# A change to a kernel

A Trainium2 kernel in raw Bass. Each change is traced through the code before it is run; then its result is given, and at the end why.

## The inputs

From the reference program:

~~~python
kernel_name = 'mk_rec_standalone_d1_rec_r8_054f4d'
~~~

The reference program's inputs, by name, type and shape:

~~~text
r_sequence_ids: int32 [1024, 200]
r_retrieved_indices: int32 [1024, 50]
L0_rec_item_embeddings: float32 [12500, 512]
L0_rec_W_rec: float32 [512, 512]
L0_rec_b_rec: float32 [512]
L0_rec_gate_W: float32 [512, 1024]
L0_rec_gate_b: float32 [512]
L0_rec_proj_W: float32 [12500, 512]
L0_rec_proj_b: float32 [12500]
~~~

## The kernel

This version passes the check below.

~~~python
from contextlib import ExitStack
import concourse.bass as bass
from concourse import mybir
ACT = mybir.ActivationFunctionType
ALU = mybir.AluOpType
AX = mybir.AxisListType
F32 = mybir.dt.float32
F32R = mybir.dt.float32r
F16 = mybir.dt.float16
BF16 = mybir.dt.bfloat16
I32 = mybir.dt.int32
P = 128
BATCH, SEQ, TOPK, ITEMS, HID = 1024, 200, 50, 12500, 512
KT = HID // P
HI = -(-ITEMS // P)
SEQ_B = SEQ - P
ROWS_B = SEQ_B + TOPK
COLS_B = 2 * HI
VALID = P
CHUNK = 256
CHUNKS = BATCH // CHUNK
BT = CHUNK // P
G = 8
GROUPS = CHUNK // G
QUAD = G // 2
E_UNITS = HI // 2
E_LOOPS, E_REST = divmod(E_UNITS, 4)
NCOL = 500
NBLK = ITEMS // NCOL
W_UNITS = 2 * NBLK
PAIRS = NBLK // 2
EARLY = GROUPS - 2 * PAIRS
assert E_REST == 1 and NBLK == 2 * PAIRS + 1 and HI % 2 == 0 and ROWS_B <= P
RAW = 4
E_PER = [sum((u + 2) % RAW == s for u in range(E_UNITS)) for s in range(RAW)]
W_PER = [sum(w % RAW == s for w in range(W_UNITS)) for s in range(RAW)]
EVEN, ODD = PAIRS + 1, PAIRS
def e_loads(c, slot, i):
    return (E_PER[slot] + W_PER[slot]) * c + i + 1
def w_loads(c, slot, i):
    return (E_PER[slot] + W_PER[slot]) * c + E_PER[slot] + i + 1
EXPONENT, LEAST, RAISED, INVERSE = 255 << 23, 15 << 23, 14 << 23, 254 << 23
STEPS = 3 * KT + 1 + 2 + 6
def build(nc, ids_a, ids_b, emb, w_rec, b_rec, w_gate, b_gate, w_proj, b_proj, out):
    out_v = out.rearrange("(c b p) n -> c p b n", b=BT, p=P)
    with ExitStack() as ctx:
        def sb(name, shape, dt):
            return ctx.enter_context(nc.sbuf_tensor(name, shape, dt))
        def sem(name):
            return ctx.enter_context(nc.semaphore(name))
        counts = sb("counts", [P, HI, 2 * CHUNK], BF16)
        raw = sb("raw", [P, RAW, 2 * HID], F32)
        e_high = sb("e_high", [P, 4, HID], F16)
        e_low = sb("e_low", [P, 4, HID], F16)
        w_high = sb("w_high", [P, 4, NCOL], F32R)
        w_low = sb("w_low", [P, 4, NCOL], F32R)
        onehot = sb("onehot", [P, 2, (2 * P + 3 * HI) * G], BF16)
        ramp = sb("ramp", [P, VALID + HI, G], BF16)
        stage_mem = sb("stage_mem", [P, KT * HID], F32)
        bias_mem = sb("bias_mem", [P, KT * CHUNK], F32)
        wrec_sb = sb("wrec_sb", [P, KT, HID], F32)
        wgate_user = sb("wgate_user", [P, KT, HID], F32)
        user = sb("user", [P, KT, CHUNK], F32)
        mix_high = sb("mix_high", [P, KT, CHUNK], F32R)
        mix_low = sb("mix_low", [P, KT, CHUNK], F32R)
        raw_ids = sb("raw_ids", [P, 2, CHUNK], I32)
        ids = sb("ids", [P, 5, CHUNK], BF16)
        mask = sb("mask", [P, 2, CHUNK], BF16)
        recip = sb("recip", [P, CHUNK], F32)
        ones = sb("ones", [P, P], BF16)
        brec_sb = sb("brec_sb", [P, KT], F32)
        bgate_sb = sb("bgate_sb", [P, KT], F32)
        row = sb("row", [P, 1], I32)
        is_hist = sb("is_hist", [P, 1], F32)
        wrap = sb("wrap", [P, 1], F32)
        retr_valid = sb("retr_valid", [P, 1], F32)
        abs_sums = sb("abs_sums", [P, HI], F32)
        exponent = sb("exponent", [P, 2], I32)
        unscale = sb("unscale", [P, HI], I32)
        scale = sb("scale", [P, HI], I32)
        scale_f, unscale_f = scale[:, :].bitcast(F32), unscale[:, :].bitcast(F32)
        def flat(t):
            return t[:, :, :].rearrange("p a b -> p (a b)")
        def by_tile(view):
            return view.rearrange("p (k b) -> p k b", k=KT)
        pooled = by_tile(flat(e_high).bitcast(F32))
        gate = by_tile(flat(e_low).bitcast(F32))
        stage = stage_mem[:, 0:2 * BT * NCOL].rearrange("p (s b n) -> p s b n", s=2, b=BT)
        wgate_retr = stage_mem[:, :].rearrange("p (k n) -> p k n", k=KT)
        bias = bias_mem[:, 0:2 * NCOL].rearrange("p (s n) -> p s n", s=2)
        retrieved = by_tile(bias_mem[:, :])
        abs_out = bias_mem[:, 0:HID].bitcast(BF16).rearrange("p (t n) -> p t n", t=2)
        place, item = user[:, 0:2, :], user[:, 2:4, :].bitcast(I32)
        acc = ctx.enter_context(nc.psum_tensor("acc", [P, 4, 512], F32))
        table = ctx.enter_context(nc.psum_tensor("table", [P, 2, QUAD, 256], F32))
        lengths = table[:, 0, 0, 0:CHUNK]
        def onehots(slot):
            lo = onehot[:, slot, 0:2 * P * G].rearrange("p (f v g) -> p f v g", f=2, g=G)
            hi = onehot[:, slot, 2 * P * G:].rearrange("p (f v g) -> p f v g", f=3, g=G)
            return lo, hi
        ids_loaded = sem("ids_loaded")
        small_loaded = sem("small_loaded")
        raw_loaded = [sem(f"raw_loaded{s}") for s in range(RAW)]
        gate_loaded = sem("gate_loaded")
        bias_loaded = [sem(f"bias_loaded{s}") for s in range(2)]
        stored = [sem(f"stored{s}") for s in range(2)]
        ramps_ready = sem("ramps_ready")
        dve_step = sem("dve_step")
        ids_ready = sem("ids_ready")
        lengths_ready = sem("lengths_ready")
        abs_ready = sem("abs_ready")
        scale_ready = sem("scale_ready")
        onehot_ready = sem("onehot_ready")
        table_ready = sem("table_ready")
        table_taken = sem("table_taken")
        e_high_ready = sem("e_high_ready")
        e_low_ready = sem("e_low_ready")
        e_used = sem("e_used")
        pooled_ready = sem("pooled_ready")
        retr_ready = sem("retr_ready")
        user_done = sem("user_done")
        user_ready = sem("user_ready")
        gate_done = sem("gate_done")
        gate_ready = sem("gate_ready")
        mix_ready = sem("mix_ready")
        w_high_ready = sem("w_high_ready")
        w_low_ready = sem("w_low_ready")
        w_used = sem("w_used")
        logits_taken = sem("logits_taken")
        block = ctx.enter_context(nc.Block())
        @block.sync
        def _(sp):
            def load_ids(c):
                if not isinstance(c, int) or c > 0:
                    sp.wait_ge(ids_ready, c)
                for n, src in enumerate((ids_a, ids_b)):
                    sp.dma_start(raw_ids[:, n, :], src[:, bass.ds(c * CHUNK, CHUNK)]).then_inc(ids_loaded, 16)
            def load_e(u, slot):
                sp.dma_start(raw[:, slot, :], emb[bass.ds(u, 1)].rearrange("a p n -> p (a n)"))\
                    .then_inc(raw_loaded[slot], 16)
            def load_w(w, slot):
                sp.dma_start(raw[:, slot, 0:2 * NCOL], w_proj[bass.ds(w, 1)].rearrange("a p n -> p (a n)"))\
                    .then_inc(raw_loaded[slot], 16)
            def load_bias(n, slot):
                sp.dma_start(bias[:, slot, :], b_proj[bass.ds(n, 1), :].broadcast_to([P, NCOL]))\
                    .then_inc(bias_loaded[slot], 16)
            def store(c, n, slot):
                sp.wait_ge(logits_taken, NBLK * c + n + 1)
                sp.dma_start(out_v[c, :, :, bass.ds(n * NCOL, NCOL)], stage[:, slot, :, :])\
                    .then_inc(stored[slot], 16)
            def first_embeddings(c):
                for j in range(RAW):
                    if not isinstance(c, int) or c > 0:
                        sp.wait_ge(w_low_ready, 2 * W_UNITS * (c - 1) + 2 * (W_UNITS - 3 + j))
                    load_e(j, (j + 2) % RAW)
            def other_embeddings(c):
                with sp.Fori(1, E_LOOPS) as i:
                    for j in range(RAW):
                        sp.wait_ge(e_low_ready, HI * c + 2 * (4 * i + j - 3))
                        load_e(4 * i + j, (j + 2) % RAW)
                sp.wait_ge(e_low_ready, HI * c + 2 * (E_UNITS - 4))
                load_e(E_UNITS - 1, (E_UNITS + 1) % RAW)
            def load_gate(c):
                again = not isinstance(c, int) or c > 0
                if again:
                    sp.wait_ge(gate_done, KT * c)
                sp.dma_start(wgate_user[:, 0:2, :], w_gate[:, 0:2, :]).then_inc(gate_loaded, 16)
                if again:
                    sp.wait_ge(stored[0], 16 * EVEN * c)
                sp.dma_start(wgate_user[:, 2:4, :], w_gate[:, 2:4, :]).then_inc(gate_loaded, 16)
                if again:
                    sp.wait_ge(stored[1], 16 * ODD * c)
                sp.dma_start(wgate_retr, w_gate[:, KT:2 * KT, :]).then_inc(gate_loaded, 16)
            def first_projection(c):
                for j in range(RAW):
                    sp.wait_ge(e_low_ready, HI * c + min(2 * (E_UNITS - 2 + j), HI))
                    load_w(j, j)
            def logits(c):
                def load_block(i, b):
                    for h in range(2):
                        sp.wait_ge(w_low_ready, 2 * W_UNITS * c + 2 * (4 * i + 2 * b + h - 3))
                        load_w(4 * i + 2 * b + h, 2 * b + h)
                load_block(1, 0)
                sp.wait_ge(mix_ready, KT * (c + 1))
                load_bias(0, 0)
                load_bias(1, 1)
                with sp.Fori(1, PAIRS) as i:
                    for b in range(2):
                        load_block(i + b, 1 - b)
                        store(c, 2 * i - 2 + b, b)
                        load_bias(2 * i + b, b)
                store(c, NBLK - 3, 0)
                load_bias(NBLK - 1, 0)
            def last_stores(c):
                store(c, NBLK - 2, 1)
                store(c, NBLK - 1, 0)
            def turn(c, more):
                logits(c - 1)
                first_embeddings(c)
                last_stores(c - 1)
                if more:
                    load_ids(c + 1)
                other_embeddings(c)
                load_gate(c)
                first_projection(c)
            load_ids(0)
            first_embeddings(0)
            sp.dma_start(wrec_sb[:, :, :], w_rec).then_inc(small_loaded, 16)
            sp.dma_start(brec_sb[:, :], b_rec).then_inc(small_loaded, 16)
            sp.dma_start(bgate_sb[:, :], b_gate).then_inc(small_loaded, 16)
            load_ids(1)
            other_embeddings(0)
            load_gate(0)
            first_projection(0)
            with sp.Fori(1, CHUNKS - 1) as c:
                turn(c, True)
            turn(CHUNKS - 1, False)
            logits(CHUNKS - 1)
            last_stores(CHUNKS - 1)
            sp.wait_ge(stored[0], 16 * EVEN * CHUNKS)
            sp.wait_ge(stored[1], 16 * ODD * CHUNKS)
        @block.gpsimd
        def _(pool):
            nc.gpsimd.iota(row[:, :], pattern=[[0, 1]], base=0, channel_multiplier=1).then_inc(ramps_ready, 1)
            nc.gpsimd.iota(ramp[:, :, :], pattern=[[1, VALID + HI], [0, G]], base=0, channel_multiplier=0,
                           allow_small_or_imprecise_dtypes=True).then_inc(ramps_ready, 1)
            nc.gpsimd.memset(ones[:, :], 1.0).then_inc(ramps_ready, 1)
        @block.scalar
        def _(act):
            def abs_unit(i, j):
                slot = (j + 2) % RAW
                act.wait_ge(raw_loaded[slot], 16 * e_loads(0, slot, i + j // 4))
                for t in range(2):
                    tile = 8 * i + 2 * j + t
                    if not isinstance(tile, int) or tile >= 2:
                        act.wait_ge(abs_ready, tile - 1)
                    nc.scalar.activation(abs_out[:, t, :], raw[:, slot, t * HID:(t + 1) * HID], ACT.Abs,
                                         accum_out=abs_sums[:, bass.ds(tile, 1)]).then_inc(abs_ready, 1)
            def take_tables(c, g):
                for q in range(2):
                    act.wait_ge(table_ready, 2 * (GROUPS * c + g) + q + 1)
                    to = counts[:, :, :].rearrange("p h (w b) -> p w h b", w=2)
                    nc.scalar.activation(
                        to[:, :, :, bass.ds(g * G + q * QUAD, QUAD)],
                        table[:, q, :, 0:COLS_B].rearrange("p b (w h) -> p w h b", w=2),
                        ACT.Copy).then_inc(table_taken, 1)
            def high_e(c, i, j, wait_used):
                slot = (j + 2) % RAW
                act.wait_ge(raw_loaded[slot], 16 * e_loads(c, slot, i))
                for t in range(2):
                    tile = 8 * i + 2 * j + t
                    if wait_used or j >= 2:
                        act.wait_ge(e_used, HI * c + tile - 3)
                    nc.scalar.activation(e_high[:, (2 * j + t) % 4, :], raw[:, slot, t * HID:(t + 1) * HID],
                                         ACT.Copy, scale=scale_f[:, bass.ds(tile, 1)]).then_inc(e_high_ready, 1)
            def sums(c, first):
                def unit(i, j, wait_used=True):
                    if first:
                        abs_unit(i, j + 1)
                        act.wait_ge(scale_ready, 4 * i + j + 1)
                    high_e(c, i, j, wait_used)
                for j in range(1 if first else 0, 4):
                    unit(0, j, False)
                with act.Fori(1, E_LOOPS) as i:
                    for j in range(4):
                        unit(i, j)
                if first:
                    act.wait_ge(scale_ready, E_UNITS)
                high_e(c, E_LOOPS, 0, True)
            def high_w(c, i, b, wait_used):
                for k in range(KT):
                    slot = 2 * b + k // 2
                    if k % 2 == 0:
                        act.wait_ge(raw_loaded[slot], 16 * w_loads(c, slot, i))
                    if wait_used:
                        act.wait_ge(w_used, 2 * W_UNITS * c + 8 * i + 4 * b + k - 3)
                    nc.scalar.activation(w_high[:, k, :], raw[:, slot, k % 2 * NCOL:(k % 2 + 1) * NCOL],
                                         ACT.Copy).then_inc(w_high_ready, 1)
            def mix(c, tables):
                act.wait_ge(e_used, HI * (c + 1))
                for k in range(KT):
                    act.wait_ge(pooled_ready, KT * c + k + 1)
                    nc.scalar.activation(retrieved[:, k, :], acc[:, k, CHUNK:2 * CHUNK], ACT.Copy,
                                         scale=1.0 / TOPK).then_inc(retr_ready, 1)
                if tables:
                    take_tables(c + 1, 0)
                act.wait_ge(small_loaded, 48)
                for o in range(KT):
                    act.wait_ge(user_done, KT * c + o + 1)
                    nc.scalar.activation(user[:, o, :], acc[:, o, 0:CHUNK], ACT.Identity,
                                         bias=brec_sb[:, o:o + 1]).then_inc(user_ready, 1)
                if tables:
                    take_tables(c + 1, 1)
                high_w(c, 0, 0, False)
                for o in range(KT):
                    act.wait_ge(gate_done, KT * c + o + 1)
                    nc.scalar.activation(gate[:, o, :], acc[:, o, 0:CHUNK], ACT.Sigmoid,
                                         bias=bgate_sb[:, o:o + 1]).then_inc(gate_ready, 1)
                    if tables:
                        take_tables(c + 1, o + 2)
                if tables:
                    take_tables(c + 1, 6)
            def logits(c, tables):
                def block_of(i, b):
                    high_w(c, i, b, True)
                    if tables:
                        take_tables(c + 1, 2 * i + b + EARLY - 1)
                high_w(c, 0, 1, True)
                if tables:
                    take_tables(c + 1, EARLY - 1)
                    take_tables(c + 1, EARLY)
                with act.Fori(1, PAIRS) as i:
                    block_of(i, 0)
                    block_of(i, 1)
                high_w(c, PAIRS, 0, True)
                if tables:
                    take_tables(c + 1, GROUPS - 1)
            def turn(c):
                mix(c - 1, True)
                logits(c - 1, True)
                act.wait_ge(mix_ready, KT * c)
                sums(c, False)
            abs_unit(0, 0)
            abs_unit(0, 1)
            with act.Fori(0, GROUPS // 2 - 1) as i:
                take_tables(0, 2 * i)
                take_tables(0, 2 * i + 1)
            act.wait_ge(scale_ready, 1)
            high_e(0, 0, 0, False)
            take_tables(0, GROUPS - 2)
            take_tables(0, GROUPS - 1)
            sums(0, True)
            with act.Fori(1, CHUNKS - 1) as c:
                turn(c)
            turn(CHUNKS - 1)
            mix(CHUNKS - 1, False)
            logits(CHUNKS - 1, False)
        @block.vector
        def _(dve):
            base, taken = [0], [0]
            def then(ins):
                taken[0] += 1
                ins.then_inc(dve_step, 1)
                dve.wait_ge(dve_step, base[0] + taken[0])
            def clamp_ids(c):
                dve.wait_ge(ids_loaded, 32 * (c + 1))
                then(nc.vector.tensor_scalar(place[:, 1, :], raw_ids[:, 1, :], 0.0, wrap[:, :], ALU.is_lt, ALU.mult))
                nc.vector.tensor_scalar(place[:, 0, :], raw_ids[:, 0, :], -1.0, None, ALU.add)
                then(nc.vector.scalar_tensor_tensor(place[:, 1, :], raw_ids[:, 1, :], is_hist[:, :],
                                                    place[:, 1, :], ALU.subtract, ALU.add))
                then(nc.vector.tensor_scalar(item, place, 0.0, float(ITEMS - 1), ALU.max, ALU.min))
                nc.vector.tensor_scalar(mask[:, 0, :], raw_ids[:, 0, :], 0.0, None, ALU.not_equal)
                then(nc.vector.tensor_scalar(mask[:, 1, :], raw_ids[:, 1, :], 0.0, is_hist[:, :],
                                             ALU.not_equal, ALU.mult))
            def split_items(c):
                hi_part, lo_part = place.bitcast(I32), item
                then(nc.vector.tensor_scalar(hi_part, item, 7, None, ALU.logical_shift_right))
                then(nc.vector.tensor_scalar(lo_part, item, P - 1, None, ALU.bitwise_and))
                nc.vector.tensor_copy(ids[:, 0:2, :], lo_part)
                nc.vector.scalar_tensor_tensor(ids[:, 2:4, :], mask[:, :, :], float(VALID), hi_part,
                                               ALU.mult, ALU.add)
                nc.vector.tensor_scalar(ids[:, 4, :], hi_part[:, 1, :], retr_valid[:, :], None, ALU.add)\
                    .then_inc(ids_ready, 1)
                dve.wait_ge(ids_ready, c + 1)
            def make_onehots(c, g, slot, parts=(0, 1), free=True):
                if free and 0 in parts:
                    dve.wait_ge(table_ready, 2 * (GROUPS * c + g) - 2)
                for n in parts:
                    view = onehots(slot)[n]
                    values = (ramp[:, 0:P, :], ramp[:, VALID:VALID + HI, :])[n]
                    at = ids[:, (0, 2)[n]:(2, 5)[n], bass.ds(g * G, G)]
                    ins = nc.vector.tensor_tensor(view, values.unsqueeze(1).broadcast_to(list(view.shape)),
                                                  at.unsqueeze(2).broadcast_to(list(view.shape)), ALU.is_equal)
                    if n == 1:
                        ins.then_inc(onehot_ready, 1)
            def find_scales(i, j):
                two = bass.ds(8 * i + 2 * j, 2)
                dve.wait_ge(abs_ready, 8 * i + 2 * j + 2)
                then(nc.vector.tensor_scalar(exponent[:, :], abs_sums[:, two].bitcast(I32), EXPONENT, None,
                                             ALU.bitwise_and))
                then(nc.vector.tensor_scalar(unscale[:, two], exponent[:, :], float(LEAST), float(-RAISED),
                                             ALU.max, ALU.add))
                nc.vector.tensor_scalar(scale[:, two], unscale[:, two], -1.0, float(INVERSE), ALU.mult, ALU.add)\
                    .then_inc(scale_ready, 1)
            def low_e(c, i, j):
                slot = (j + 2) % RAW
                for t in range(2):
                    s = (2 * j + t) % 4
                    tile = bass.ds(8 * i + 2 * j + t, 1)
                    nc.vector.tensor_scalar(counts[:, tile, :], counts[:, tile, :], unscale_f[:, tile], None, ALU.mult)
                    dve.wait_ge(e_high_ready, HI * c + 8 * i + 2 * j + t + 1)
                    nc.vector.scalar_tensor_tensor(e_low[:, s, :], raw[:, slot, t * HID:(t + 1) * HID],
                                                   scale_f[:, tile], e_high[:, s, :], ALU.mult, ALU.subtract)\
                        .then_inc(e_low_ready, 1)
            def begin_sums(c, first):
                dve.wait_ge(table_taken, 2 * GROUPS * (c + 1))
                for j in range(2):
                    if first:
                        find_scales(0, j + 1)
                    low_e(c, 0, j)
            def sums(c, more, first):
                def a_round(i, js=range(4)):
                    for j in js:
                        if first:
                            find_scales(i, j + 1)
                        low_e(c, i, j)
                a_round(0, (2, 3))
                dve.wait_ge(lengths_ready, c + 1)
                then(nc.vector.tensor_scalar(recip[:, :], lengths, 1.0, None, ALU.max))
                then(nc.vector.reciprocal(recip[:, :], recip[:, :]))
                if more:
                    a_round(1)
                    clamp_ids(c + 1)
                    a_round(2)
                    split_items(c + 1)
                    a_round(3)
                    make_onehots(c + 1, 0, 0)
                    a_round(4)
                    make_onehots(c + 1, 1, 1)
                steps, done, begin = 8 if first else 0, base[0] + taken[0], 5 if more else 1
                with dve.Fori(begin, E_LOOPS) as i:
                    if first:
                        base[0], taken[0] = done + steps * (i - begin), 0
                    a_round(i)
                if first:
                    base[0], taken[0] = done + steps * (E_LOOPS - begin), 0
                low_e(c, E_LOOPS, 0)
            def low_w(c, i, b, ks):
                for k in ks:
                    dve.wait_ge(w_high_ready, 2 * W_UNITS * c + 8 * i + 4 * b + k + 1)
                    nc.vector.tensor_tensor(w_low[:, k, :], raw[:, 2 * b + k // 2, k % 2 * NCOL:(k % 2 + 1) * NCOL],
                                            w_high[:, k, :].bitcast(F32), ALU.subtract).then_inc(w_low_ready, 1)
            def mix(c, tables):
                dve.wait_ge(e_used, HI * (c + 1))
                for k in range(KT):
                    nc.vector.tensor_tensor(pooled[:, k, :], acc[:, k, 0:CHUNK], recip[:, :], ALU.mult)\
                        .then_inc(pooled_ready, 1)
                if tables:
                    make_onehots(c + 1, 2, 0)
                dve.wait_ge(user_ready, KT * (c + 1))
                then(nc.vector.tensor_tensor(pooled, user[:, :, :], retrieved, ALU.subtract))
                if tables:
                    make_onehots(c + 1, 3, 1)
                low_w(c, 0, 0, range(KT))
                for o in range(KT):
                    dve.wait_ge(gate_ready, KT * c + o + 1)
                    then(nc.vector.tensor_tensor(pooled[:, o, :], pooled[:, o, :], gate[:, o, :], ALU.mult))
                    then(nc.vector.tensor_tensor(pooled[:, o, :], pooled[:, o, :], retrieved[:, o, :], ALU.add))
                    then(nc.vector.tensor_copy(mix_high[:, o, :], pooled[:, o, :]))
                    nc.vector.tensor_tensor(mix_low[:, o, :], pooled[:, o, :], mix_high[:, o, :].bitcast(F32),
                                            ALU.subtract).then_inc(mix_ready, 1)
                    if tables:
                        make_onehots(c + 1, o + 4, o % 2)
            def take_logits(c, i, b, wait_stored=True):
                dve.wait_ge(w_used, 2 * W_UNITS * c + 4 * (2 * i + b + 1))
                dve.wait_ge(bias_loaded[b], 16 * ((EVEN, ODD)[b] * c + i + 1))
                if wait_stored:
                    dve.wait_ge(stored[b], 16 * ((EVEN, ODD)[b] * c + i))
                nc.vector.tensor_tensor(stage[:, b, :, :], acc[:, 2 * b:2 * b + 2, 0:NCOL],
                                        bias[:, b, :].unsqueeze(1).broadcast_to([P, BT, NCOL]), ALU.add)\
                    .then_inc(logits_taken, 1)
            def logits(c, tables, after):
                def block_of(i, b):
                    for half in range(2):
                        low_w(c, i, b, (2 * half, 2 * half + 1))
                        if tables:
                            make_onehots(c + 1, 2 * i + b + EARLY, b, (half,))
                low_w(c, 0, 1, (0, 1))
                if tables:
                    make_onehots(c + 1, EARLY, 0)
                low_w(c, 0, 1, (2, 3))
                if tables:
                    make_onehots(c + 1, EARLY + 1, 1)
                take_logits(c, 0, 0, False)
                block_of(1, 0)
                take_logits(c, 0, 1, False)
                block_of(1, 1)
                take_logits(c, 1, 0)
                with dve.Fori(2, PAIRS) as i:
                    block_of(i, 0)
                    take_logits(c, i - 1, 1)
                    block_of(i, 1)
                    take_logits(c, i, 0)
                low_w(c, PAIRS, 0, range(KT))
                take_logits(c, PAIRS - 1, 1)
                after()
                take_logits(c, PAIRS, 0)
            def turn(c, more):
                mix(c - 1, True)
                logits(c - 1, True, lambda: begin_sums(c, False))
                sums(c, more, False)
            dve.wait_ge(ramps_ready, 1)
            then(nc.vector.tensor_scalar(is_hist[:, :], row[:, :], float(SEQ_B), None, ALU.is_lt))
            then(nc.vector.tensor_scalar(wrap[:, :], is_hist[:, :], float(-ITEMS), float(ITEMS), ALU.mult, ALU.add))
            then(nc.vector.tensor_scalar(retr_valid[:, :], is_hist[:, :], float(-VALID), float(VALID),
                                         ALU.mult, ALU.add))
            clamp_ids(0)
            split_items(0)
            dve.wait_ge(ramps_ready, 3)
            make_onehots(0, 0, 0, free=False)
            make_onehots(0, 1, 1, free=False)
            find_scales(0, 0)
            with dve.Fori(1, GROUPS // 2) as i:
                for j in range(2):
                    make_onehots(0, 2 * i + j, j)
            begin_sums(0, True)
            sums(0, True, True)
            start = base[0] + taken[0]
            with dve.Fori(1, CHUNKS - 1) as c:
                base[0], taken[0] = start + STEPS * (c - 1), 0
                turn(c, True)
                assert taken[0] == STEPS
            base[0], taken[0] = start + STEPS * (CHUNKS - 2), 0
            turn(CHUNKS - 1, False)
            mix(CHUNKS - 1, False)
            logits(CHUNKS - 1, False, lambda: None)
        @block.tensor
        def _(pe):
            def tables(c, g, slot, wait_taken=True):
                lo, hi = onehots(slot)
                hi_of_b = hi[:, 1:3, :, :].rearrange("p f v g -> p (f v) g")
                pe.wait_ge(onehot_ready, GROUPS * c + g + 1)
                for q in range(2):
                    if wait_taken:
                        pe.wait_ge(table_taken, 2 * (GROUPS * c + g) + q - 1)
                    for j in range(QUAD):
                        u = q * QUAD + j
                        nc.tensor.matmul(table[:, q, j, 0:COLS_B], lo[0:ROWS_B, 1, :, u],
                                         hi_of_b[0:ROWS_B, :, u],
                                         start=True, stop=False)
                        last = nc.tensor.matmul(table[:, q, j, 0:HI], lo[:, 0, :, u], hi[:, 0, :, u],
                                                start=False, stop=True)
                    last.then_inc(table_ready, 1)
            def sum_tile(c, i, j, first=False, final=False):
                tile = 8 * i + j
                pe.wait_ge(e_low_ready, HI * c + tile + 1)
                for k in (2, 3, 0, 1):
                    if first and k == 0 and (not isinstance(c, int) or c > 0):
                        pe.wait_ge(logits_taken, NBLK * c)
                    for part in (e_high, e_low):
                        last = nc.tensor.matmul(
                            acc[:, k, :], part[:, j % 4, k * P:(k + 1) * P],
                            counts[:, bass.ds(tile, 1), :].rearrange("p a b -> p (a b)"),
                            start=first and part is e_high, stop=final and part is e_low)
                last.then_inc(e_used, 1)
            def sums(c):
                pe.wait_ge(table_taken, 2 * GROUPS * (c + 1))
                pe.wait_ge(ids_ready, c + 1)
                nc.tensor.matmul(lengths, ones[:, :], mask[:, 0, :], start=True, stop=False)
                nc.tensor.matmul(lengths, ones[:, :], mask[:, 1, :], start=False, stop=True)\
                    .then_inc(lengths_ready, 1)
                if not isinstance(c, int) or c > 0:
                    pe.wait_ge(logits_taken, NBLK * c - 1)
                for j in range(8):
                    sum_tile(c, 0, j, first=j == 0)
                with pe.Fori(1, E_LOOPS) as i:
                    for j in range(8):
                        sum_tile(c, i, j)
                sum_tile(c, E_LOOPS, 0)
                sum_tile(c, E_LOOPS, 1, final=True)
            def mix(c, with_tables):
                if with_tables:
                    tables(c + 1, 0, 0)
                pe.wait_ge(small_loaded, 48)
                pe.wait_ge(pooled_ready, KT * (c + 1))
                for o in range(KT):
                    pe.wait_ge(retr_ready, KT * c + o + 1)
                    for k in range(KT):
                        last = nc.tensor.matmul(acc[:, o, 0:CHUNK], wrec_sb[:, k, o * P:(o + 1) * P],
                                                pooled[:, k, :], start=k == 0, stop=k == KT - 1)
                    last.then_inc(user_done, 1)
                if with_tables:
                    tables(c + 1, 1, 1)
                pe.wait_ge(gate_loaded, 48 * (c + 1))
                pe.wait_ge(user_ready, KT * (c + 1))
                for o in range(KT):
                    for k in range(2 * KT):
                        weights, rhs = (wgate_retr, retrieved) if k < KT else (wgate_user, user)
                        last = nc.tensor.matmul(acc[:, o, 0:CHUNK], weights[:, k % KT, o * P:(o + 1) * P],
                                                rhs[:, k % KT, :], start=k == 0, stop=k == 2 * KT - 1)
                    last.then_inc(gate_done, 1)
                    if with_tables:
                        tables(c + 1, o + 2, o % 2)
                if with_tables:
                    tables(c + 1, KT + 2, KT % 2)
            def logits_block(c, i, b, wait_taken):
                if wait_taken:
                    pe.wait_ge(logits_taken, NBLK * c + 2 * i + b - 1)
                for k in range(KT):
                    pe.wait_ge(w_low_ready, 2 * W_UNITS * c + 8 * i + 4 * b + k + 1)
                    for t in range(BT):
                        to = acc[:, 2 * b + t, 0:NCOL]
                        high, low = (m[:, k, t * P:(t + 1) * P] for m in (mix_high, mix_low))
                        nc.tensor.matmul(to, high, w_high[:, k, :], start=k == 0, stop=False)
                        nc.tensor.matmul(to, high, w_low[:, k, :], start=False, stop=False)
                        last = nc.tensor.matmul(to, low, w_high[:, k, :], start=False, stop=k == KT - 1)
                    last.then_inc(w_used, 1)
            def logits(c, with_tables):
                pe.wait_ge(mix_ready, KT * (c + 1))
                def pair(i, first):
                    for b in range(2):
                        logits_block(c, i, b, not first)
                        if with_tables and first and b == 0:
                            tables(c + 1, EARLY - 1, 1)
                        if with_tables:
                            tables(c + 1, 2 * i + b + EARLY, b)
                pair(0, True)
                with pe.Fori(1, PAIRS) as i:
                    pair(i, False)
                logits_block(c, PAIRS, 0, True)
            def turn(c):
                mix(c - 1, True)
                logits(c - 1, True)
                sums(c)
            pe.wait_ge(ramps_ready, 3)
            tables(0, 0, 0, False)
            tables(0, 1, 1)
            with pe.Fori(1, GROUPS // 2) as i:
                tables(0, 2 * i, 0)
                tables(0, 2 * i + 1, 1)
            sums(0)
            with pe.Fori(1, CHUNKS - 1) as c:
                turn(c)
            turn(CHUNKS - 1)
            mix(CHUNKS - 1, False)
            logits(CHUNKS - 1, False)
def kernel(**inputs):
    import numpy as np
    import concourse.bacc as bacc
    from concourse.bass_utils import run_bass_kernel_spmd
    x = {k: np.asarray(v) for k, v in inputs.items()}
    seq, retr = x["r_sequence_ids"], x["r_retrieved_indices"]
    ids_a = np.ascontiguousarray(seq[:, :P].T)
    ids_b = np.zeros((P, BATCH), seq.dtype)
    ids_b[:SEQ_B] = seq[:, P:].T
    ids_b[SEQ_B:ROWS_B] = retr.T
    emb = x["L0_rec_item_embeddings"]
    emb_p = np.zeros((HI * P, HID), emb.dtype)
    emb_p[:ITEMS] = emb
    emb_p = np.ascontiguousarray(emb_p.reshape(E_UNITS, 2, P, HID).transpose(0, 2, 1, 3)).reshape(E_UNITS, P, 2 * HID)
    w_rec = np.ascontiguousarray(x["L0_rec_W_rec"].T.reshape(KT, P, HID).transpose(1, 0, 2))
    w_gate = np.ascontiguousarray(x["L0_rec_gate_W"].T.reshape(2 * KT, P, HID).transpose(1, 0, 2))
    w_proj = x["L0_rec_proj_W"].T.reshape(2, 2, P, NBLK, NCOL).transpose(3, 0, 2, 1, 4)
    w_proj = np.ascontiguousarray(w_proj).reshape(W_UNITS, P, 2 * NCOL)
    arrays = {
        "ids_a": ids_a, "ids_b": ids_b, "emb": emb_p, "w_rec": w_rec,
        "b_rec": np.ascontiguousarray(x["L0_rec_b_rec"].reshape(KT, P).T), "w_gate": w_gate,
        "b_gate": np.ascontiguousarray(x["L0_rec_gate_b"].reshape(KT, P).T), "w_proj": w_proj,
        "b_proj": np.ascontiguousarray(x["L0_rec_proj_b"].reshape(NBLK, NCOL)),
    }
    nc = bacc.Bacc("TRN2", target_bir_lowering=False, num_devices=1)
    args = [nc.dram_tensor(n, a.shape, mybir.dt.from_np(a.dtype), kind="ExternalInput").ap() for n, a in arrays.items()]
    out = nc.dram_tensor("logits", (BATCH, ITEMS), F32, kind="ExternalOutput").ap()
    build(nc, *args, out)
    r = run_bass_kernel_spmd(nc, [arrays], core_ids=[0])
    return r.results[0]["logits"]
~~~

## The check

Each version is built for the chip and then run in the instruction-level simulator with its race detector on. The run must end, and the outputs must be finite and agree with the reference within bounds. A version can fail by a data race, a semaphore race, a deadlock, NaN or inf, wrong values, a read of memory that it has not written, or a refusal by the build. The simulator fills memory that was never written with NaN and refuses most reads of bytes that still belong to an earlier tile.

## Change 1, to the kernel above

~~~diff
--- before.py
+++ after.py
@@ -75,6 +75,7 @@
         wrap = sb("wrap", [P, 1], F32)
         retr_valid = sb("retr_valid", [P, 1], F32)
         abs_sums = sb("abs_sums", [P, HI], F32)
+        sigmoid_out = sb("sigmoid_out", [P, 1], F32)
         exponent = sb("exponent", [P, 2], I32)
         unscale = sb("unscale", [P, HI], I32)
         scale = sb("scale", [P, HI], I32)
@@ -320,6 +321,8 @@
                 logits(c - 1, True)
                 act.wait_ge(mix_ready, KT * c)
                 sums(c, False)
+            act.wait_ge(ramps_ready, 3)
+            nc.scalar.activation(sigmoid_out[:, :], ones[:, 0:1], ACT.Sigmoid)
             abs_unit(0, 0)
             abs_unit(0, 1)
             with act.Fori(0, GROUPS // 2 - 1) as i:
@@ -562,19 +565,27 @@
                 if with_tables:
                     tables(c + 1, 0, 0)
                 pe.wait_ge(small_loaded, 48)
-                pe.wait_ge(pooled_ready, KT * (c + 1))
+                def to_user(o, k):
+                    return nc.tensor.matmul(acc[:, o, 0:CHUNK], wrec_sb[:, k, o * P:(o + 1) * P],
+                                            pooled[:, k, :], start=k == 0, stop=k == KT - 1)
+                for k in range(2):
+                    pe.wait_ge(pooled_ready, KT * c + k + 1)
+                    for o in range(KT):
+                        if k == 0:
+                            pe.wait_ge(retr_ready, KT * c + o + 1)
+                        to_user(o, k)
                 for o in range(KT):
-                    pe.wait_ge(retr_ready, KT * c + o + 1)
-                    for k in range(KT):
-                        last = nc.tensor.matmul(acc[:, o, 0:CHUNK], wrec_sb[:, k, o * P:(o + 1) * P],
-                                                pooled[:, k, :], start=k == 0, stop=k == KT - 1)
+                    for k in range(2, KT):
+                        last = to_user(o, k)
                     last.then_inc(user_done, 1)
                 if with_tables:
                     tables(c + 1, 1, 1)
                 pe.wait_ge(gate_loaded, 48 * (c + 1))
-                pe.wait_ge(user_ready, KT * (c + 1))
                 for o in range(KT):
+                    pe.wait_ge(user_ready, KT * c + o + 1)
                     for k in range(2 * KT):
+                        if o == 0 and k == KT:
+                            pe.wait_ge(user_ready, KT * (c + 1))
                         weights, rhs = (wgate_retr, retrieved) if k < KT else (wgate_user, user)
                         last = nc.tensor.matmul(acc[:, o, 0:CHUNK], weights[:, k % KT, o * P:(o + 1) * P],
                                                 rhs[:, k % KT, :], start=k == 0, stop=k == 2 * KT - 1)
@@ -587,6 +598,8 @@
                 if wait_taken:
                     pe.wait_ge(logits_taken, NBLK * c + 2 * i + b - 1)
                 for k in range(KT):
+                    if not wait_taken:
+                        pe.wait_ge(mix_ready, KT * c + k + 1)
                     pe.wait_ge(w_low_ready, 2 * W_UNITS * c + 8 * i + 4 * b + k + 1)
                     for t in range(BT):
                         to = acc[:, 2 * b + t, 0:NCOL]
@@ -596,7 +609,6 @@
                         last = nc.tensor.matmul(to, low, w_high[:, k, :], start=False, stop=k == KT - 1)
                     last.then_inc(w_used, 1)
             def logits(c, with_tables):
-                pe.wait_ge(mix_ready, KT * (c + 1))
                 def pair(i, first):
                     for b in range(2):
                         logits_block(c, i, b, not first)
~~~

### Trace

1. The diff, hunk by hunk.
- `sigmoid_out`, a new SBUF tensor `[P, 1]` F32.
- ACT, before `abs_unit(0, 0)`: `wait_ge(ramps_ready, 3)` and a Sigmoid from `ones[:, 0:1]` into `sigmoid_out`.
- PE `mix`, user part: `pooled_ready` is waited per k for k = 0, 1. The order becomes k outer for k = 0, 1, then o outer for k = 2, 3, over `acc` banks 0 to 3.
- PE `mix`, gate part: the full `user_ready` wait becomes one per o, plus a full one at o = 0, k = 4.
- `logits_block`: when `wait_taken` is false, `mix_ready` is waited per k, at `KT * c + k + 1`.
- PE `logits`: the wait `mix_ready >= KT * (c + 1)` goes.

2. Does the new Sigmoid read written bytes? `ones` is filled by the third gpsimd instruction, and each of the three increments `ramps_ready` by 1. Only the full sum gives 3, so the memset is complete. The input is SBUF bf16 and the output SBUF fp32, both legal for ScalarE. Nothing reads `sigmoid_out`, and no other name aliases it. The neighbour `abs_unit(0, 0)` writes `abs_out` and `abs_sums`, which are disjoint. The growth is a few bytes per partition.

3. Does PE read `pooled[:, 2, :]` and `pooled[:, 3, :]` too early? The new loop waits `pooled_ready` only to `KT * c + 2`. For c = 0 it waits 1, then `retr_ready` 1, 2, 3, 4 at k = 0. ACT's `retrieved` activation k runs after `act.wait_ge(pooled_ready, KT * c + k + 1)`. So `retr_ready >= 4` follows `pooled_ready >= 4`, and DVE has written all four slices before `to_user(3, 0)`. The later k = 2, 3 matmuls sit behind that on PE. At c = 3 the values are 13 to 16, with the same chain.

4. Does the first `to_user(o, 0)` write a bank still being read? DVE reads `acc[:, o, 0:CHUNK]` and ACT reads `acc[:, o, CHUNK:2 * CHUNK]`. `retr_ready >= KT * c + o + 1` means that ACT has finished bank o, and ACT itself waited for DVE's read of bank o. Meanwhile other engines touch only higher banks. The wait sits before each first write.

5. Do four open groups hurt each other? Banks are 2 KiB and `acc[:, o, :]` is 512 F32, so each o has its own bank. The Trainium skill, on PSUM, says that a first matmul clears the written bits of its own bank in the quadrants written. `to_user(1, 0)` with start therefore leaves bank 0 alone, and k = 1, 2, 3 add in place. Each group is closed at k = 3, where `last.then_inc(user_done, 1)` fires on `to_user(o, 3)`. ACT waits `user_done` at `KT * c + o + 1` and reads bank o only then.

6. Is `pooled` overwritten too soon? DVE's `pooled = user - retrieved` waits `user_ready` at `KT * (c + 1)`, hence all four `user_done` and all `to_user` reads. Closed.

7. Gate part. At o = 0 PE waits `user_ready >= KT * c + 1`: ACT has read bank 0, so start on bank 0 is ordered. The k = 0 to 3 operands are `wgate_retr` (covered by `gate_loaded`) and `retrieved` (covered by step 3). At k = 4 the wait for `KT * (c + 1)` comes before the first read of `user`. For o = 1 to 3 the value has already been met. Could this hang? ACT's user activations need `user_done`, already incremented, and `take_tables(c + 1, 0)`, whose matmuls PE issued at the start of `mix`. No cycle.

8. `logits_block`, first pair. For b = 0 the code is `to = acc[:, 2 * b + t, 0:NCOL]`, so t = 0 writes bank 0 and t = 1 writes bank 1, both already at k = 0. The operands `mix_high[:, 0, :]` and `mix_low[:, 0, :]` are covered by `mix_ready >= KT * c + 1`; k = 1, 2, 3 are covered likewise.

9. What of the banks? The removed wait at `KT * (c + 1)` also implied that ACT had finished every `gate[:, o, :]` read of `acc[:, o, 0:CHUNK]`: DVE waits `gate_ready` at `KT * c + o + 1` before mix step o. The new wait at k = 0 is `KT * c + 1`, which implies only gate o = 0, that is bank 0. Does anything else order the bank 1 write after ACT's gate read o = 1?

10. With tables (c = 0, 1, 2 in `mix`): PE runs `tables(c + 1, KT + 2, KT % 2)` before `logits`. Its q = 1 wait is `table_taken >= 2 * (GROUPS * (c + 1) + 6)`, which includes the takes of group 5. ACT issues those in `take_tables(c + 1, o + 2)` at o = 3, behind all four gate activations. The Trainium skill, on PSUM, states that ScalarE's queue is strict FIFO, so these chunks have another path.

11. Without tables: `mix(CHUNKS - 1, False)` and `logits(CHUNKS - 1, False)`, c = 3. PE issues the gate groups o = 0 to 3, then `logits_block(3, 0, 0, False)`. Its waits at k = 0 are `mix_ready >= 13` and `w_low_ready >= 2 * W_UNITS * 3 + 1 = 301`. DVE issues `low_w(c, 0, 0, range(KT))` before its gate loop, and ACT issues `high_w(c, 0, 0, False)` before its gate loop, so 301 says nothing of gate reads. `mix_ready` 13 needs `gate_ready >= 13`, only the first activation. The second activation, `gate[:, 1, :]` from `acc[:, 1, 0:CHUNK]`, increments `gate_ready` to 14, and PE waits for no descendant of that until `mix_ready >= 14` at k = 1.

12. So PE's start matmul `to = acc[:, 1, 0:NCOL]` at k = 0, t = 1 and ACT's read of bank 1 columns 0 to 255 are unordered at c = 3. PE has issued gate o = 1 long before, but no semaphore carries ACT's completion back. The Trainium skill, on PSUM, makes two engines on one bank and quadrant a collision, besides the lost partial sums.

13. Remaining: b = 1 writes banks 2 and 3, after b = 0's k = 3 waited `mix_ready >= 16`, so all gates are read. Stores, bias loads and `stage` keep their waits, since `load_bias` still waits for full `mix_ready` and `take_logits` for `w_used`. No semaphore gains or loses increments.

14. Weighing: steps 2 to 7 close. Step 12 leaves one write against read on PSUM bank 1 in the last chunk, ordered by timing alone. In practice the read probably finishes first, so values would likely be right, but the race detector looks for an order. The forecast is a data race.

Verdict before the run: it fails with a data race (chance of passing: 14 in 100).

### Result

The version failed with a data race.

~~~text
PsumBankConflict: PSUM bank conflict (core 0): PE WRITE(acc) and the earlier Activation READ(acc) both use PSUM bank 1, partitions 0-31, and nothing orders them: the earlier instruction is Activation instruction #1097 and engine PE is only synchronized with Activation instructions through #1096.
Prior Instruction I-1875 : ACT Activation wait:S[gate_done]>=14 out=[dt.float32@e_low_set+256:[[1024, 128], [1, 256]]] in=[dt.float32@acc_set+512:[[2048, 128], [1, 256]], dt.float32@bgate_sb_set+1:[[4, 128], [1, 1]], 1, 0] func=ActivationFunctionType.Sigmoid  update:S[gate_ready]++1
Current Instruction I-6100 :  PE Matmult out=[dt.float32@acc_set+512:[[2048, 128], [1, 500]]] in=[dt.float32r@w_high_set:[[2000, 128], [1, 500]], dt.float32r@mix_high_set+128:[[1024, 128], [1, 128]]] start_tensor_calc=True stop_tensor_calc=False tile_size=(128, 128) tile_position=(0, 0) 
~~~

## Trying a fix

Step 12 found this: the prior Activation, waiting `gate_done` >= 14, reads `acc` bank 1 at c = 3, while the PE start matmul, t = 1, has only `mix_ready` >= 13. The k = 0 wait must cover both banks, hence `KT * c + BT`.

~~~diff
--- before.py
+++ after.py
@@ -600,5 +600,5 @@
                 for k in range(KT):
                     if not wait_taken:
-                        pe.wait_ge(mix_ready, KT * c + k + 1)
+                        pe.wait_ge(mix_ready, KT * c + max(k + 1, BT))
                     pe.wait_ge(w_low_ready, 2 * W_UNITS * c + 8 * i + 4 * b + k + 1)
                     for t in range(BT):
~~~

At c = 3, k = 0 now waits for `mix_ready` >= 14, which follows `gate_ready` >= 14 and so the read of bank 1. Banks 2 and 3 come after the k = 3 wait for 16. The removed wait asked for all four slices before this point, so asking for two adds no cycle. The counts and memory do not change. The small risk is a second fault in the reordered user or gate groups, whose chains appear closed. Chance of passing: 94 in 100.

The patched version passed the check.

The pass confirms that waiting for `KT * c + BT` at k = 0 orders the bank 1 write after ACT's read. It is a cure by a real order between the engines. It gives up part of the split wait: PE now needs mix slice 1 before its first logits matmul. The k = 1 wait keeps its value but is already met at k = 0; the k = 2 and k = 3 waits stay per slice. No run tested the other hunks alone, and the patched version was not run on a chip.

## Why change 1 failed

The deciding rule is that two engines' accesses to one PSUM bank and quadrant need an order. The chip does not arbitrate: an overlap raises an error and mostly gives a colliding reader wrong data. Before the change, `pe.wait_ge(mix_ready, KT * (c + 1))` put all four gate reads before the first logits matmul. A chip run can end with that error and wrong values if the accesses overlap.

The trace in hindsight. The forecast before the run was right. Steps 9 to 12 decided it.

Step 12 is false in "besides the lost partial sums": the bank 1 gate group was closed by its stop matmul at k = 7, before `gate_done` reached 14, so no partial sum is open. What is at risk is finished pre-activations that the sigmoid still reads.

The pass of the patched version leaves the new Sigmoid, the regrouped user matmuls and the gate waits unobjected to in the simulator. Step 14's "values would likely be right" was not tested.

To carry over. When one full semaphore wait is split into per-index waits, check what it implied about PSUM banks as well as operands: here index k counted operand slices, while the first k already wrote two banks. Check the last chunk separately, where side paths such as the tables are absent.
